# A change to a kernel

A Trainium2 kernel in raw Bass. Each change is traced through the code before it is run; then its result is given, and at the end why.

## The inputs

The reference program's inputs, by name, type and shape:

~~~text
x: float32 [4, 256, 128]
ctx_1024: float32 [4, 256, 128]
mask_BxSxS2_ik0: int32 [4, 256, 256]
L0_xattn_w_q: float32 [128, 128]
L0_xattn_w_k: float32 [128, 128]
L0_xattn_w_v: float32 [128, 128]
L0_xattn_w_o: float32 [128, 128]
L0_xattn_b_o: float32 [128]
L0_ffn_gate_w: float32 [32, 128]
L0_ffn_gate_bias: float32 [32]
L0_ffn_expert_gate: float32 [32, 64, 128]
L0_ffn_expert_up: float32 [32, 64, 128]
L0_ffn_expert_down: float32 [32, 128, 64]
L0_ffn_shared_gate: float32 [128, 128]
L0_ffn_shared_up: float32 [128, 128]
L0_ffn_shared_down: float32 [128, 128]
~~~

## The kernel

This version passes the check below. Parts that the changes do not touch are left out, as marked.

~~~python
from contextlib import ExitStack
import numpy as np
import concourse.bass as bass
from concourse import mybir
F32 = mybir.dt.float32
F32R = mybir.dt.float32r
BF16 = mybir.dt.bfloat16
I32 = mybir.dt.int32
ALU = mybir.AluOpType
ACT = mybir.ActivationFunctionType
AX = mybir.AxisListType
P = 128
B, S, D = 4, 256, 128
H, DK = 16, 8
T = B * S
NC = T // P
QC = S // P
PAIRS = H // 2
PARTS = 3
BLOCKS = 6
STACK = BLOCKS * DK
STACKM = STACK + PARTS
HALFP = P // 2
VW = 32
VSLOT = VW // 2
E, I = 32, 64
NG, GE = 4, 8
TOPK = 8
FF = E * I + 2 * I
NI = FF // P
HALF = T // 2
HC = HALF // P
MASKED = -float(2**30)
QSCALE = float(1.0 / np.sqrt(np.float32(DK)))
EPS = 1e-5
ROUTED_SCALING = 2.5
# ... lines 37 to 49 stand in the diff
        def sb_twice(first, then):
            with ExitStack() as early:
                before = [early.enter_context(nc.sbuf_tensor(*t)) for t in first]
            return before, [sb(*t) for t in then]
        def psum(name, shape, dt=F32):
            return ctx.enter_context(nc.psum_tensor(name, shape, dt))
        def sem(name):
            return ctx.enter_context(nc.semaphore(name))
        x_sb = sb("x_sb", [P, NC, D], F32)
# ... lines 59 to 61 left out
        id_sb = sb("id_sb", [P, P], F32)
        idb_sb = sb("idb_sb", [P, P], BF16)
        m_sb = sb("m_sb", [P, 2, B, QC, S], I32)
        mq_sb, mt_sb = m_sb[:, 0], m_sb[:, 1]
        biasq = sb("biasq", [P, B, QC, S], BF16)
        biast = sb("biast", [P, B, QC, S], BF16)
        top_bias = sb("top_bias", [P, NC], F32)
        any_key = sb("any_key", [P, NC], F32)
        stats = sb("stats", [P, NC, 6], F32)
        mean_var = sb("mean_var", [P, NC, 2], F32)
        vareps = sb("vareps", [P, NC], F32)
        rstd = sb("rstd", [P, NC], F32)
        rs = sb("rs", [P, NC], F32)
        minus_half = sb("minus_half", [P, NC], F32)
        xn = sb("xn", [P, NC, D], F32)
        xnT = sb("xnT", [P, T], F32)
        stack = sb("stack", [P, PAIRS, 2, T], BF16)
        vs = sb("vs", [P, NC, H, VW], F32)
        def vs_of(u):
            return vs[:, :, :, :].rearrange("p c (g u j) w -> p (c g) u j w", u=2, j=4)[:, :, u]
        top = sb("top", [P, B, QC, H], F32)
        top_rest = sb("top_rest", [P, QC, H], F32)
        ntop = sb("ntop", [P, QC, PARTS, H], BF16)
        ntopT = sb("ntopT", [PARTS * H, 2, S], BF16)
        (prob,), (gate, gu, hid, hidh, hidl) = sb_twice(
# ... lines 87 to 98 stand in the diff
        onT = sb("onT", [P, S], F32)
        stats2 = sb("stats2", [P, NC, 6], F32)
        mean_var2 = sb("mean_var2", [P, NC, 2], F32)
        vareps2 = sb("vareps2", [P, NC], F32)
        rstd2 = sb("rstd2", [P, NC], F32)
        xn2 = xn
        x1 = xnT[:, :].rearrange("p (c d) -> p c d", d=D)
        xh = sb("xh", [P, T], F32R)
        xl = sb("xl", [P, T], F32R)
        gw_sb = sb("gw_sb", [P, E], F32)
        gwh = sb("gwh", [P, E], F32R)
        gwl = sb("gwl", [P, E], F32R)
        gb_sb = sb("gb_sb", [P, E], F32)
        w_sb = sb("w_sb", [P, FF], F32)
        wgh = sb("wgh", [P, FF], F32R)
        wgl = sb("wgl", [P, FF], F32R)
        wuh = sb("wuh", [P, FF], F32R)
# ... lines 116 to 122 stand in the diff
        gscore = sb("gscore", [P, HC, 10], F32)
        gbest = sb("gbest", [P, HC, 8], F32)
        gtake = sb("gtake", [P, HC, 8], F32)
        gleft = sb("gleft", [P, HC, 10], F32)
        gmask = sb("gmask", [P, HC, NG], F32)
        cmask = sb("cmask", [P, HC, E], F32)
        ebest = sb("ebest", [P, HC, 8], F32)
        eleft = sb("eleft", [P, HC, E], F32)
# ... lines 131 to 139 stand in the diff
        o_ps = psum("o_ps", [P, 512])
        m_ps = psum("m_ps", [P, 512])
        m_psb = m_ps[:, :].bitcast(BF16)
        d_xrest, d_ctxrest = sem("loaded_x_rest"), sem("loaded_ctx_rest")
        d_x, d_wq, d_wk, d_wv, d_wo = (sem(f"loaded_{n}") for n in ("x", "wq", "wk", "wv", "wo"))
# ... lines 145 to 151 stand in the diff
        m_out = [sem(f"maxima_in_dram{b}") for b in range(B)]
        m_in = [sem(f"maxima_loaded{b}") for b in range(B)]
        pool_set = sem("pool_set")
        bo_added = sem("bo_added")
        biasq_ready = sem("biasq_ready")
        biast_ready = sem("biast_ready")
# ... lines 158 to 174 left out
        p_ready = sem("p_ready")
        pv_done = sem("pv_done")
        oT_ready = sem("oT_ready")
        m_written = sem("m_written")
        m_read = sem("m_read")
# ... lines 180 to 183 left out
        rstd2_ready = sem("rstd2_ready")
        xn2_ready = sem("xn2_ready")
        xh_ready, xl_ready = sem("xh_ready"), sem("xl_ready")
        w_rounded = sem("w_rounded")
# ... lines 188 to 196 stand in the diff
        wd_split = sem("wd_split")
        down_done = sem("down_done")
        yT_ready = sem("yT_ready")
        stored = sem("stored")
        uses = [("xnT", 0), ("xnT", 1), ("ntop", 0), ("xnT", 2), ("xnT", 3)]
        for b in range(B):
            if b == B - 1:
                uses += [("eneg", 0)]
            if b >= 1:
                uses += [("o", b - 1, 1), ("on", b - 1), ("proj", b - 1)]
# ... lines 207 to 220 stand in the diff
            return t_ps[:, 0, 0:KSPANS[i][1]]
        def q_place(b):
            return t_ps[:, 0 if b == B - 1 else 1, 0:S]
        block = ctx.enter_context(nc.Block())
        @block.sync
        def _(sp):
            xv = x.rearrange("(c p) d -> p c d", p=P)
            sp.dma_start(x_sb[:, 0:QC, :], xv[:, 0:QC, :]).then_inc(d_x, 16)
            sp.dma_start(mq_sb[:, 0, :, :], maskq[0].rearrange("(c p) k -> p c k", p=P)).then_inc(d_mq[0], 16)
            sp.dma_start(wk_sb[:, :], wkT).then_inc(d_wk, 16)
            sp.dma_start(ctxT_sb[:, 0:S], ctxT[:, 0:S]).then_inc(d_ctx, 16)
            sp.dma_start(id_sb[:, :], ident).then_inc(d_id, 16)
            sp.dma_start(wq_sb[:, :], wqT).then_inc(d_wq, 16)
            sp.dma_start(x_sb[:, QC:NC, :], xv[:, QC:NC, :]).then_inc(d_xrest, 16)
            def to_dram(which, parts, span, part, count, block, times, out):
                t0, n = span
                src = parts[:, part:part + count, t0:t0 + n]
                if times > 1:
                    src = src.broadcast_to([P, times, n])
                sp.dma_start(qk_dram[block:block + count * times, :, which, t0:t0 + n].rearrange("c r t -> r c t"),
                             src).then_inc(out, 16)
            def k_to_dram(i):
                sp.wait_ge(k_low, i + 1)
                for block, count in ((0, 3), (3, 2), (5, 1)):
                    to_dram(1, kp, KSPANS[i], 0, count, block, 1, k_out[i])
            def q_to_dram(i):
                sp.wait_ge(q_high, 2 * i + 1)
                to_dram(0, qp, QSPANS[i], 0, 1, 0, 3, q_out[i])
                sp.wait_ge(q_high, 2 * i + 2)
                to_dram(0, qp, QSPANS[i], 1, 1, 3, 2, q_out[i])
                sp.wait_ge(q_low, i + 1)
                to_dram(0, qp, QSPANS[i], 2, 1, 5, 1, q_out[i])
            def stacks_back(b):
                t0, n = QSPANS[b]
                sp.wait_ge(k_out[span_of(b)], 48)
                sp.wait_ge(q_out[b], 48)
                src = qk_dram.rearrange("c (d j p) w t -> j (c d) (p w) t", d=DK, j=2)
                for j in range(2):
                    sp.dma_start(stack[HALFP * j:HALFP * j + STACK, :, :, t0:t0 + n].rearrange("r p w t -> r (p w) t"),
                                 src[j, :, :, t0:t0 + n]).then_inc(stack_in[b], 16)
            sp.dma_start(wv_sb[:, :], wvT).then_inc(d_wv, 16)
            sp.dma_start(idb_sb[:, :], identb).then_inc(d_idb, 16)
            k_to_dram(0)
            sp.dma_start(ctxT_sb[:, S:T], ctxT[:, S:T]).then_inc(d_ctxrest, 16)
            sp.dma_start(mq_sb[:, 1, :, :], maskq[1].rearrange("(c p) k -> p c k", p=P)).then_inc(d_mq[1], 16)
# ... lines 266 to 270 left out
            for b in range(B):
                sp.wait_ge(ntopT_ready, b + 1)
                sp.dma_start(m_dram[b], ntopT[:, b % 2, :]).then_inc(m_out[b], 16)
                sp.wait_ge(m_out[b], 16)
                src = m_dram[b].rearrange("(c p j) t -> j c p t", c=PARTS, j=2)
                for j in range(2):
                    sp.dma_start(stack[HALFP * j + STACK:HALFP * j + STACKM, :, 0, b * S:(b + 1) * S],
                                 src[j]).then_inc(m_in[b], 16)
                if b == 0:
                    k_to_dram(2)
# ... lines 281 to 289 stand in the diff
            nc.gpsimd.memset(minus_half[:, :], -0.5).then_inc(pool_set, 1)
            pool.wait_ge(pool_set, 1)
            for n, (a, e) in enumerate(((0, QC), (QC, NC))):
                pool.wait_ge(var_ready, n + 1)
# ... lines 294 to 302 left out
            pool.wait_ge(biasq_ready, 2)
            for b in range(2, B):
                pool.wait_ge(d_mq[b], 16)
                nc.gpsimd.tensor_scalar(biasq[:, b, :, :], mq_sb[:, b, :, :], 0.0, MASKED,
                                        ALU.is_equal, ALU.mult).then_inc(biasq_ready, 1)
            pool.dma_start(w_sb[:, :], wgT).then_inc(d_wg, 16)
            for b in range(B):
                pool.wait_ge(d_mt[b], 16)
                nc.gpsimd.tensor_scalar(biast[:, b, :, :], mt_sb[:, b, :, :], 0.0, MASKED,
                                        ALU.is_equal, ALU.mult).then_inc(biast_ready, 1)
            pool.dma_start(bo_sb[:, :], bo.partition_broadcast(P)).then_inc(d_bo, 16)
            pool.dma_start(wo_sb[:, :], woT).then_inc(d_wo, 16)
            pool.dma_start(gw_sb[:, :], gwT).then_inc(d_gw, 16)
            pool.dma_start(gb_sb[:, :], gbias.partition_broadcast(P)).then_inc(d_gb, 16)
            pool.wait_ge(d_bo, 16)
            pool.wait_ge(xn_ready, NC)
            for c in range(NC):
                last = nc.gpsimd.tensor_tensor(xb_sb[:, c, :], x_sb[:, c, :], bo_sb[:, :], ALU.add)
            last.then_inc(bo_added, 1)
            pool.wait_ge(d_gw, 16)
            nc.gpsimd.tensor_copy(gwh[:, :], gw_sb[:, :]).then_inc(gw_split, 1)
            pool.wait_ge(gw_split, 1)
            nc.gpsimd.tensor_tensor(gwl[:, :], gw_sb[:, :], gwh[:, :].bitcast(F32), ALU.subtract).then_inc(gw_split, 1)
            def rstd2_step(b):
                pool.wait_ge(var2_ready, b + 1)
                cs = slice(QC * b, QC * b + QC)
                nc.gpsimd.tensor_tensor(rstd2[:, cs], vareps2[:, cs], minus_half[:, cs], ALU.pow).then_inc(rstd2_ready, 1)
            for r, (hi, lo) in enumerate(((wgh, wgl), (wuh, wul))):
                pool.wait_ge(w_rounded, PIECES * (r + 1))
                nc.gpsimd.tensor_tensor(lo[:, :], w_sb[:, :], hi[:, :].bitcast(F32), ALU.subtract).then_inc(w_split, 1)
                if r == 0:
                    pool.wait_ge(m_in[1], 32)
                    pool.wait_ge(w_split, 1)
                    pool.dma_start(w_sb[:, :], wuT).then_inc(d_wu, 16)
# ... lines 337 to 343 stand in the diff
            nc.gpsimd.tensor_tensor(wdl[:, :, :], wd_sb[:, :, :], wdh[:, :, :].bitcast(F32),
                                    ALU.subtract).then_inc(wd_split, 1)
            rstd2_step(2)
            for k in range(2 * NI):
# ... lines 348 to 350 left out
                nc.gpsimd.tensor_tensor(hidl[:, k % PART_RING, :], hid[:, k % 3, :],
                                        hidh[:, k % PART_RING, :].bitcast(F32), ALU.subtract).then_inc(hidl_ready, 1)
        @block.tensor
        def _(pe):
            def m_use(*key):
                n = use(*key)
                if n:
                    pe.wait_ge(m_read, n)
            def k_proj(i):
# ... lines 360 to 363 left out
                nc.tensor.matmul(k_place(i), wk_sb[:, :], ctxT_sb[:, t0:t0 + n],
                                 start=True, stop=True).then_inc(k_ps, 1)
            def x_transposes(i):
# ... lines 367 to 369 left out
                for c in range(n // P):
                    last = nc.tensor.transpose(m_ps[:, c * P:(c + 1) * P], xn[:, t0 // P + c, :], id_sb[:, :])
                last.then_inc(m_written, 1)
# ... lines 373 to 385 left out
            def v_proj(i):
                pe.wait_ge(v_ready if i else d_wv, 2 * i if i else 16)
                for c in range(4):
                    last = nc.tensor.matmul(o_ps[:, c * P:(c + 1) * P],
                                            ctxT_sb[:, (4 * i + c) * P:(4 * i + c + 1) * P], wv_sb[:, :],
                                            start=True, stop=True)
                last.then_inc(v_ps, 1)
            def scores(n):
# ... lines 394 to 398 left out
                if p == 0:
                    pe.wait_ge(biasq_ready, b + 1)
# ... lines 401 to 404 left out
                for c in range(QC):
                    for j in range(2):
                        rows = slice(HALFP * j, HALFP * j + STACK)
                        last = nc.tensor.matmul(s_ps[:, r + j, c * S:(c + 1) * S],
# ... lines 409 to 411 left out
                last.then_inc(s_ready, 1)
            def scores_t(n):
                b, p = pair_col[n]
                t0 = b * S
                if n == 0:
                    pe.wait_ge(k_rest, len(KSPANS))
                    pe.wait_ge(q_rest, B)
                    pe.wait_ge(d_ones, 32)
                if p == 0:
                    pe.wait_ge(biast_ready, b + 1)
                    pe.wait_ge(m_in[b], 32)
                def mask(j):
                    if n >= 1:
                        pe.wait_ge(p_ready, 2 * n - 1 + j)
# ... lines 426 to 445 left out
            def pv(q):
                b, g, u = q // 4, q // 2 % 2, q % 2
                pe.wait_ge(p_ready, 4 * q + 4)
# ... lines 449 to 453 left out
                for c in range(QC):
                    for j in range(4):
                        n = 2 * q + j // 2
                        last = nc.tensor.matmul(o_ps[VW * j:VW * (j + 1), g * S:(g + 1) * S],
# ... lines 458 to 460 left out
                                                skip_group_check=True)
                last.then_inc(pv_done, 1)
            def ntop_transpose(b):
                m_use("ntop", b)
                pe.wait_ge(ntop_ready, b + 1)
                for c in range(QC):
                    last = nc.tensor.transpose(m_psb[0:PARTS * H, c * P:(c + 1) * P], ntop[:, c, :, :], idb_sb[:, :])
                last.then_inc(m_written, 1)
            def o_transpose(b, half):
                m_use("o", b, half)
                pe.wait_ge(oT_ready, 2 * b + half + 1)
                for c in range(QC):
                    last = nc.tensor.transpose(m_ps[:, c * P:(c + 1) * P], oT[:, half, c * P:(c + 1) * P], id_sb[:, :])
                last.then_inc(m_written, 1)
            def on_transpose(b):
                m_use("on", b)
                pe.wait_ge(o_ready, 2 * b + 2)
                for c in range(QC):
                    last = nc.tensor.transpose(m_ps[:, c * P:(c + 1) * P], o_sb[:, QC * b + c, :], id_sb[:, :])
                last.then_inc(m_written, 1)
            def out_proj(b):
# ... lines 482 to 485 left out
                for c in range(QC):
                    last = nc.tensor.matmul(m_ps[:, c * P:(c + 1) * P], onT[:, c * P:(c + 1) * P], wo_sb[:, :],
                                            start=True, stop=True)
                last.then_inc(m_written, 1)
            def xn2_transpose(b):
                m_use("xn2T", b)
                pe.wait_ge(xn2_ready, b + 1)
                for c in range(QC):
                    last = nc.tensor.transpose(m_ps[:, c * P:(c + 1) * P], xn2[:, QC * b + c, :], id_sb[:, :])
                last.then_inc(m_written, 1)
            def logits(b):
                m_use("logit", b)
# ... lines 498 to 500 left out
                t = slice(b * S, (b + 1) * S)
                out = m_ps[0:E, 0:S]
# ... lines 503 to 505 left out
            def eneg_transpose(f):
                m_use("eneg", f)
                pe.wait_ge(eneg_ready, 2 * f + 2)
                for c in range(HC):
                    last = nc.tensor.transpose(m_ps[:, c * E:(c + 1) * E],
                                               eneg[0:E, (HC * f + c) * P:(HC * f + c + 1) * P], id_sb[0:E, 0:E])
# ... lines 512 to 521 stand in the diff
            def residual(f):
                if f == 0:
                    pe.wait_ge(oT_ready, 2 * B)
                else:
                    m_use("wT", 1)
                    pe.wait_ge(m_read, use("wT", 1) + 1)
                pe.wait_ge(x1_ready, 2 * f + 2)
                for c in range(HC):
# ... lines 530 to 539 stand in the diff
                    pe.wait_ge(w_split, 2)
                for r, (hi, lo, ready, free) in enumerate(((wgh, wgl, g_ready, gate_ready),
                                                           (wuh, wul, u_ready, gu_ready))):
                    if k >= 2:
                        pe.wait_ge(free, k - 1)
                    out = s_ps[:, 2 * r + k % 2, :]
# ... lines 546 to 574 stand in the diff
            k_proj(0)
            pe.wait_ge(d_id, 16)
            x_transposes(0)
            pe.wait_ge(d_wq, 16)
# ... lines 579 to 597 left out
            for n in range(NP):
                b, p = pair_col[n]
                if n >= 1 and n + AHEAD < NP:
# ... lines 601 to 611 left out
                    on_transpose(b - 1)
                if b >= 1 and p == 3:
                    out_proj(b - 1)
                if p == 4 and b + 1 < B:
# ... lines 616 to 631 stand in the diff
                     6: lambda: xn2_transpose(B - 1), 7: lambda: logits(B - 1), 8: lambda: eneg_transpose(1),
                     NI - 1: lambda: w_transpose(1), NI: lambda: residual(1)}
# ... lines 634 to 640 stand in the diff
        @block.scalar
        def _(act):
            def high_part(i, ps, place, span, parts, high, scale):
                t0, n = span
                act.wait_ge(ps, i + 1)
                nc.scalar.activation(parts[:, 0, t0:t0 + n], place, ACT.Copy, scale=scale).then_inc(high, 1)
            def mid_part(i, span, parts, high, rest_ready, rest):
                t0, n = span
                act.wait_ge(rest_ready, i + 1)
                nc.scalar.activation(parts[:, 1, t0:t0 + n], rest[:, 0:n], ACT.Copy).then_inc(high, 1)
            def v_copy(i):
                act.wait_ge(v_ps, i + 1)
                for u in range(2):
                    src = o_ps[:, :].rearrange("p (c u j d) -> p c u j d", u=2, j=4, d=DK)[:, :, u]
                    nc.scalar.activation(vs_of(u)[:, 8 * i:8 * i + 8, :, u * VSLOT:u * VSLOT + DK], src,
                                         ACT.Copy).then_inc(v_ready, 1)
            def xnT_copy(i):
                t0, n = QSPANS[i]
                act.wait_ge(m_written, use("xnT", i) + 1)
                nc.scalar.activation(xnT[:, t0:t0 + n], m_ps[:, 0:n], ACT.Copy).then_inc(m_read, 1)
                act.wait_ge(m_read, use("xnT", i) + 1)
                act.sem_inc(xnT_ready, 1)
            def ntopT_copy(b):
# ... lines 664 to 666 left out
                nc.scalar.activation(ntopT[:, b % 2, :], m_psb[0:PARTS * H, 0:S], ACT.Copy).then_inc(m_read, 1)
                act.wait_ge(m_read, use("ntop", b) + 1)
                act.sem_inc(ntopT_ready, 1)
            def exp(n):
                if n >= 4:
                    act.wait_ge(pv_done, (n - 4) // 2 + 1)
                for j in range(2):
                    act.wait_ge(t_ready, 2 * n + j + 1)
                    nc.scalar.activation(prob[:, n % 4, j, :, :].rearrange("p c q -> p (c q)"), t_ps[:, j, :],
                                         ACT.Exp).then_inc(p_ready, 1)
            def oT_copy(h):
                act.wait_ge(pv_done, 2 * h + 2)
                if h >= 2:
                    act.wait_ge(m_written, use("o", h // 2 - 1, h % 2) + 1)
                nc.scalar.activation(oT[:, h % 2, :], o_ps[:, h % 2 * S:(h % 2 + 1) * S], ACT.Copy).then_inc(oT_ready, 1)
            def onT_copy(b):
                act.wait_ge(m_written, use("on", b) + 1)
                nc.scalar.activation(onT[:, :], m_ps[:, 0:S], ACT.Copy).then_inc(m_read, 1)
                act.wait_ge(m_read, use("on", b) + 1)
                act.sem_inc(onT_ready, 1)
            def xh_copy(b):
                act.wait_ge(m_written, use("xn2T", b) + 1)
                nc.scalar.activation(xh[:, b * S:(b + 1) * S], m_ps[:, 0:S], ACT.Copy).then_inc(xh_ready, 1)
            def eneg_step(b):
                act.wait_ge(m_written, use("logit", b) + 1)
# ... lines 692 to 702 stand in the diff
                c = slice(i * FF // PIECES, (i + 1) * FF // PIECES)
                nc.scalar.activation((wgh, wuh)[r][:, c], w_sb[:, c], ACT.Copy).then_inc(w_rounded, 1)
            def silu(k):
                act.wait_ge(g_ready, k + 1)
# ... lines 707 to 709 left out
            def hidden_high(k):
                act.wait_ge(hid_ready, k + 1)
                if k >= PART_RING:
                    act.wait_ge(down_done, k - PART_RING + 1)
                nc.scalar.activation(hidh[:, k % PART_RING, :], hid[:, k % 3, :], ACT.Copy).then_inc(hidh_ready, 1)
            def wd_high(i):
                if i == 0:
# ... lines 717 to 719 left out
                    act.wait_ge(d_wd, 16)
                c = slice(i * FF // PIECES, (i + 1) * FF // PIECES)
                nc.scalar.activation(wdh[:, :, :].rearrange("p c d -> p (c d)")[:, c],
                                     wd_sb[:, :, :].rearrange("p c d -> p (c d)")[:, c], ACT.Copy).then_inc(wd_split, 1)
            def y_copy(f):
                act.wait_ge(down_done, (f + 1) * NI)
                bank = o_ps if f == 0 else m_ps
                nc.scalar.activation(yT[:, f * HALF:(f + 1) * HALF], bank[:, :], ACT.Copy).then_inc(yT_ready, 1)
            def k_high_part(i):
                high_part(i, k_ps, k_place(i), KSPANS[i], kp, k_high, 1.0)
            def k_mid_part(i):
                mid_part(i, KSPANS[i], kp, k_high, k_rest, rest_k)
# ... lines 732 to 748 left out
            for j in range(2):
                act.dma_start(stack[HALFP * j + STACK:HALFP * j + STACKM, :, 1, :],
                              ones.rearrange("c (p t) -> c p t", p=PAIRS)).then_inc(d_ones, 16)
# ... lines 752 to 760 left out
            for n in range(NP):
# ... lines 762 to 768 left out
                    w_high(1, n - 12)
                if 16 <= n < 16 + PIECES:
                    wd_high(n - 16)
                if b >= 1 and p == 2:
# ... lines 773 to 787 stand in the diff
                    silu(k)
                hidden_high(k - 1)
                if k in steps:
                    steps[k]()
            y_copy(1)
        @block.vector
        def _(dve):
            chain = [0]
            def link(ins):
                chain[0] += 1
                ins.then_inc(dve_step, 1)
                dve.wait_ge(dve_step, chain[0])
            def bias_q(b):
                dve.wait_ge(d_mq[b], 16)
                link(nc.vector.tensor_scalar(biasq[:, b, :, :], mq_sb[:, b, :, :], 0.0, MASKED,
                                             ALU.is_equal, ALU.mult))
                dve.sem_inc(biasq_ready, 1)
            def keys_left(b):
                if b >= 2:
                    dve.wait_ge(biasq_ready, b + 1)
                cs = slice(QC * b, QC * b + QC)
                link(nc.vector.tensor_reduce(top_bias[:, cs], biasq[:, b, :, :], AX.X, ALU.max))
                link(nc.vector.tensor_scalar(any_key[:, cs], top_bias[:, cs], MASKED, None, ALU.is_gt))
            def moments(a, e, src, st, mv, ve, ready):
                for c in range(a, e):
                    last = nc.vector.bn_stats(st[:, c, :], src[:, c, :])
                link(last)
                for c in range(a, e):
                    last = nc.vector.bn_aggr(mv[:, c, :], st[:, c, :])
                link(last)
                nc.vector.tensor_scalar(ve[:, a:e], mv[:, a:e, 1], EPS, None, ALU.add).then_inc(ready, 1)
            def normalise(i):
# ... lines 820 to 822 left out
                for c in range(a, e):
                    nc.vector.tensor_scalar(xn[:, c, :], x_sb[:, c, :], mean_var[:, c, 0:1], rs[:, c:c + 1],
                                            ALU.subtract, ALU.mult).then_inc(xn_ready, 1)
            def rest_step(i, place, span, parts, high, rest_ready, rest, scale):
                t0, n = span
                dve.wait_ge(high, 2 * i + 1)
                nc.vector.scalar_tensor_tensor(out=rest[:, 0:n], in0=place, scalar=scale,
                                               in1=parts[:, 0, t0:t0 + n], op0=ALU.mult,
                                               op1=ALU.subtract).then_inc(rest_ready, 1)
            def low_step(i, span, parts, high, rest_ready, rest, low):
# ... lines 833 to 835 left out
                nc.vector.tensor_tensor(parts[:, 2, t0:t0 + n], rest[:, 0:n], parts[:, 1, t0:t0 + n],
                                        ALU.subtract).then_inc(low, 1)
# ... lines 838 to 844 left out
            def minus_top(b):
# ... lines 846 to 852 left out
                nc.vector.tensor_tensor(ntop[:, :, 2, :], top_rest[:, :, :], ntop[:, :, 1, :],
                                        ALU.subtract).then_inc(ntop_ready, 1)
            def divide(b, half):
# ... lines 856 to 860 left out
                link(nc.vector.tensor_tensor(dst.rearrange("q c (h d) -> q c h d", d=DK), src[:, :, :, 0:DK],
                                             zinv[:, :, :].unsqueeze(3).broadcast_to([P, QC, H // 2, DK]), ALU.mult))
                dve.sem_inc(m_read, 1)
                dve.sem_inc(o_ready, 1)
            def x1_add(b):
                dve.wait_ge(m_written, use("proj", b) + 1)
                if b == 0:
                    dve.wait_ge(bo_added, 1)
                cs = slice(QC * b, QC * b + QC)
                link(nc.vector.tensor_tensor(x1[:, cs, :], m_ps[:, 0:S].rearrange("p (c d) -> p c d", c=QC),
                                             xb_sb[:, cs, :], ALU.add))
                dve.sem_inc(m_read, 1)
                dve.sem_inc(x1_ready, 1)
            def x1_moments(b):
                moments(QC * b, QC * b + QC, x1, stats2, mean_var2, vareps2, var2_ready)
            def normalise2(b):
                dve.wait_ge(rstd2_ready, b + 1)
                for c in range(QC * b, QC * b + QC):
                    last = nc.vector.tensor_scalar(xn2[:, c, :], x1[:, c, :], mean_var2[:, c, 0:1],
                                                   rstd2[:, c:c + 1], ALU.subtract, ALU.mult)
                last.then_inc(xn2_ready, 1)
            def xl_step(b):
                dve.wait_ge(xh_ready, b + 1)
                t = slice(b * S, (b + 1) * S)
                link(nc.vector.tensor_tensor(xl[:, t], m_ps[:, 0:S], xh[:, t].bitcast(F32), ALU.subtract))
                dve.sem_inc(m_read, 1)
                dve.sem_inc(xl_ready, 1)
# ... lines 888 to 894 stand in the diff
                        dve.wait_ge(d_gb, 16)
                        dve.wait_ge(pool_set, 2)
                    link(nc.vector.tensor_scalar(wfin[:, cs, :], m_ps[:, 0:HC * E].rearrange("p (c e) -> p c e", c=HC),
                                                 1.0, None, ALU.add))
                    dve.sem_inc(m_read, 1)
                    link(nc.vector.reciprocal(score[:, cs, :], wfin[:, cs, :]))
                    link(nc.vector.tensor_tensor(choice[:, cs, :], score[:, cs, :],
                                                 gb_sb[:, :].unsqueeze(1).broadcast_to([P, HC, E]), ALU.add))
                def best_of_groups():
                    for c in chunks:
                        for g in range(NG):
                            last = nc.vector.max(gtop[:, c, g, :], choice[:, c, g * GE:(g + 1) * GE])
                    link(last)
                def group_scores():
                    link(nc.vector.tensor_tensor(gscore[:, cs, 0:NG], gtop[:, cs, :, 0], gtop[:, cs, :, 1], ALU.add))
                    for c in chunks:
                        last = nc.vector.max(gbest[:, c, :], gscore[:, c, :])
                    link(last)
                    link(nc.vector.tensor_copy(gtake[:, cs, 0:2], gbest[:, cs, 0:2]))
                def chosen_groups():
                    for c in chunks:
                        last = nc.vector.match_replace(gleft[:, c, :], gtake[:, c, :], gscore[:, c, :], TAKEN)
                    link(last)
                    link(nc.vector.tensor_scalar(gmask[:, cs, :], gleft[:, cs, 0:NG], TAKEN, None, ALU.is_equal))
                    link(nc.vector.tensor_tensor(cmask[:, cs, :].rearrange("p c (g e) -> p c g e", e=GE),
                                                 choice[:, cs, :].rearrange("p c (g e) -> p c g e", e=GE),
                                                 gmask[:, cs, :].unsqueeze(3).broadcast_to([P, HC, NG, GE]), ALU.mult))
                def chosen_experts():
                    for c in chunks:
                        last = nc.vector.max(ebest[:, c, :], cmask[:, c, :])
                    link(last)
                    for c in chunks:
                        last = nc.vector.match_replace(eleft[:, c, :], ebest[:, c, :], cmask[:, c, :], TAKEN)
                    link(last)
                def chosen_scores():
# ... lines 930 to 964 stand in the diff
                low_step(i, KSPANS[i], kp, k_high, k_rest, rest_k, k_low)
            def q_rest_step(i):
                rest_step(i, q_place(i), QSPANS[i], qp, q_high, q_rest, rest_q[:, i % 2, :], QSCALE)
            def q_low_step(i):
                low_step(i, QSPANS[i], qp, q_high, q_rest, rest_q[:, i % 2, :], q_low)
# ... lines 970 to 977 left out
            moments(QC, NC, x_sb, stats, mean_var, vareps, var_ready)
# ... lines 979 to 997 left out
            keys_left(3)
            normalise(3)
            row_max(PAIRS + 1)
            q_rest_step(3)
# ... lines 1002 to 1008 stand in the diff
                    row_max(n + AHEAD)
                    if (n + AHEAD) % PAIRS == PAIRS - 1:
                        minus_top((n + AHEAD) // PAIRS)
                if b >= 1 and p == 1:
# ... lines 1013 to 1022 left out
                if b == B - 1:
                    for i in first_routing.get(p, ()):
                        routing(0)[i]()
            steps = {2: lambda: divide(B - 1, 1), 4: lambda: x1_add(B - 1), 5: lambda: x1_moments(B - 1),
                     6: lambda: normalise2(B - 1), 7: lambda: xl_step(B - 1)}
            steps.update({NI - 8 + n: step for n, step in enumerate(routing(1))})
            for k in range(2 * NI):
# ... lines 1030 to 1032 left out
_OUT = "outT"
def kernel(**inputs):
    import ml_dtypes
    import concourse.bacc as bacc
    from concourse.bass_utils import run_bass_kernel_spmd
    a = {k: np.asarray(v) for k, v in inputs.items()}
    bf = ml_dtypes.bfloat16
    def in_turn(w):
# ... lines 1041 to 1050 stand in the diff
        "wqT": by_feature(a["L0_xattn_w_q"]),
        "wkT": by_feature(a["L0_xattn_w_k"]),
        "wvT": in_turn(a["L0_xattn_w_v"]).T,
        "woT": a["L0_xattn_w_o"].T,
# ... lines 1055 to 1057 left out
        "gwT": a["L0_ffn_gate_w"].T,
        "gbias": a["L0_ffn_gate_bias"],
        "wgT": np.concatenate([a["L0_ffn_expert_gate"].reshape(E * I, D), a["L0_ffn_shared_gate"]]).T,
        "wuT": np.concatenate([a["L0_ffn_expert_up"].reshape(E * I, D), a["L0_ffn_shared_up"]]).T,
        "wdT": np.concatenate([a["L0_ffn_expert_down"].transpose(0, 2, 1).reshape(E * I, D),
# ... lines 1063 to 1069 stand in the diff
    nc = bacc.Bacc("TRN2", target_bir_lowering=False, num_devices=1)
# ... lines 1071 to 1077 stand in the diff
    return r.results[0][_OUT].T.reshape(B, S, D)
~~~

## The check

Each version is built for the chip and then run in the instruction-level simulator with its race detector on. The run must end, and the outputs must be finite and agree with the reference within bounds. A version can fail by a data race, a semaphore race, a deadlock, NaN or inf, wrong values, a read of memory that it has not written, or a refusal by the build. The simulator fills memory that was never written with NaN and refuses most reads of bytes that still belong to an earlier tile.

## Change 1, to the kernel above

~~~diff
--- before.py
+++ after.py
@@ -37,13 +37,14 @@
 FILL = -3.0e38
 TAKEN = 3.0e38
 PART_RING = 4
+WB_RING = 3
 LAG = 2
 PIECES = 4
 AHEAD = 12
 KSPANS = [(0, S), (S, S), (2 * S, 2 * S)]
 QSPANS = [(b * S, S) for b in range(B)]
 def build(nc, x, ctxT, wqT, wkT, wvT, woT, bo, maskq, maskT, gwT, gbias, wgT, wuT, wdT,
-          ident, identb, sel, ones, qk_dram, m_dram, outT):
+          ident, identb, ones, qk_dram, m_dram, w_dram, outT):
     with ExitStack() as ctx:
         def sb(name, shape, dt):
             return ctx.enter_context(nc.sbuf_tensor(name, shape, dt))
@@ -87,12 +88,12 @@
             [("prob", [P, 4, 2, QC, S], F32)],
             [("gate", [P, 3, HALF], F32), ("gu", [P, 2, HALF], F32), ("hid", [P, 3, HALF], F32),
              ("hidh", [P, PART_RING, HALF], F32R), ("hidl", [P, PART_RING, HALF], F32R)])
-        (ctxT_sb, qp, kp, rest_q, rest_k, wq_sb, wk_sb, wv_sb), (wdh, wdl, eneg, wparts) = sb_twice(
+        (ctxT_sb, qp, kp, rest_q, rest_k, wq_sb, wk_sb, wv_sb), (wdh, wdl, eneg, wfin) = sb_twice(
             [("ctxT_sb", [P, T], F32), ("qp", [P, PARTS, T], BF16), ("kp", [P, PARTS, T], BF16),
              ("rest_q", [P, 2, S], F32), ("rest_k", [P, HALF], F32),
              ("wq_sb", [P, P], F32), ("wk_sb", [P, P], F32), ("wv_sb", [P, P], F32)],
             [("wdh", [P, NI, D], F32R), ("wdl", [P, NI, D], F32R), ("eneg", [P, T], F32),
-             ("wparts", [P, NC, PARTS, E], BF16)])
+             ("wfin", [P, HC, E], F32)])
         oT = sb("oT", [P, 2, S], F32)
         zinv = sb("zinv", [P, QC, H // 2], F32)
         o_sb = sb("o_sb", [P, NC, D], F32)
@@ -116,7 +117,7 @@
         wul = sb("wul", [P, FF], F32R)
         m_flat = m_sb[:, :, :, :, :].rearrange("p a b c k -> p (a b c k)")
         wd_sb = m_flat[:, 0:FF].bitcast(F32).rearrange("p (c d) -> p c d", d=D)
-        sel_sb = m_flat[0:PARTS * E, FF:FF + (NI - 1) * P // 2].bitcast(BF16)
+        wb_sb = m_flat[:, FF:FF + WB_RING * HALF].bitcast(F32).rearrange("p (n t) -> p n t", n=WB_RING)
         score = sb("score", [P, HC, E], F32)
         choice = sb("choice", [P, HC, E], F32)
         gtop = sb("gtop", [P, HC, NG, 8], F32)
@@ -131,9 +132,7 @@
         wsel = sb("wsel", [P, HC, E], F32)
         wsum = sb("wsum", [P, HC], F32)
         winv = sb("winv", [P, HC], F32)
-        wfin = sb("wfin", [P, HC, E], F32)
-        wrest = sb("wrest", [P, HC, E], F32)
-        wT = sb("wT", [PARTS * E, T], BF16)
+        w_rows = eneg
         yT = x_sb[:, :, :].rearrange("p c d -> p (c d)")
         s_ps = psum("s_ps", [P, 4, 512])
         t_ps = psum("t_ps", [P, 2, 512])
@@ -145,7 +144,7 @@
         d_ctx, d_id, d_idb, d_bo = (sem(f"loaded_{n}") for n in ("ctx", "ident", "identb", "bo"))
         d_mq = [sem(f"loaded_maskq{b}") for b in range(B)]
         d_mt = [sem(f"loaded_maskT{b}") for b in range(B)]
-        d_gw, d_gb, d_wg, d_wu, d_wd, d_sel, d_ones = (sem(f"loaded_{n}") for n in ("gw", "gb", "wg", "wu", "wd", "sel", "ones"))
+        d_gw, d_gb, d_wg, d_wu, d_wd, d_ones = (sem(f"loaded_{n}") for n in ("gw", "gb", "wg", "wu", "wd", "ones"))
         q_out = [sem(f"q_parts_in_dram{b}") for b in range(B)]
         k_out = [sem(f"k_parts_in_dram{i}") for i in range(len(KSPANS))]
         stack_in = [sem(f"stacks_loaded{b}") for b in range(B)]
@@ -188,9 +187,11 @@
         w_split = sem("w_split")
         gw_split = sem("gw_split")
         eneg_ready = sem("eneg_ready")
-        wparts_ready = sem("wparts_ready")
-        wT_ready = sem("wT_ready")
-        g_ready, u_ready, wb_ready = sem("g_ready"), sem("u_ready"), sem("wb_ready")
+        wfin_ready = sem("wfin_ready")
+        w_rows_ready = sem("w_rows_ready")
+        w_out = [sem(f"routing_in_dram{f}") for f in range(2)]
+        wb_in = [sem(f"routing_loaded{n}") for n in range(WB_RING)]
+        g_ready, u_ready = sem("g_ready"), sem("u_ready")
         gate_ready = sem("gate_ready")
         gu_ready = sem("gu_ready")
         hid_ready, hidh_ready, hidl_ready = sem("hid_ready"), sem("hidh_ready"), sem("hidl_ready")
@@ -207,14 +208,21 @@
             if b + 1 < B:
                 uses += [("ntop", b + 1)]
             uses += [("o", b, 0)]
+            if b == B - 1:
+                uses += [("wT", 0)]
             if b >= 1:
                 uses += [("xn2T", b - 1), ("logit", b - 1)]
-        uses += [("wT", 0), ("o", B - 1, 1), ("on", B - 1), ("proj", B - 1), ("xn2T", B - 1), ("logit", B - 1),
+        uses += [("o", B - 1, 1), ("on", B - 1), ("proj", B - 1), ("xn2T", B - 1), ("logit", B - 1),
                  ("eneg", 1), ("wT", 1)]
         def use(*key):
             return uses.index(tuple(key))
         pair_col = [(b, p) for b in range(B) for p in range(PAIRS)]
         NP = len(pair_col)
+        def chunk_of(k):
+            f, i = divmod(k, NI)
+            c = (i - f) % NI
+            return f, c, (f * (NI - 1) + c if c < NI - 1 else None)
+        step_of = {chunk_of(k)[2]: k for k in range(2 * NI)}
         def span_of(b):
             return min(b, len(KSPANS) - 1)
         def k_place(i):
@@ -281,9 +289,25 @@
                     for late in range(2, B):
                         q_to_dram(late)
                         stacks_back(late)
-            for f in range(2):
+            def store(f):
                 sp.wait_ge(yT_ready, f + 1)
                 sp.dma_start(outT[:, f * HALF:(f + 1) * HALF], yT[:, f * HALF:(f + 1) * HALF]).then_inc(stored, 16)
+            sp.wait_ge(biasq_ready, B)
+            sp.wait_ge(biast_ready, B)
+            for f in range(2):
+                sp.wait_ge(w_rows_ready, f + 1)
+                sp.dma_start(w_dram[f], w_rows[0:E, f * HALF:(f + 1) * HALF]).then_inc(w_out[f], 16)
+                sp.wait_ge(w_out[f], 16)
+                for c in range(NI - 1):
+                    n = f * (NI - 1) + c
+                    if n >= WB_RING:
+                        sp.wait_ge(hid_ready, step_of[n - WB_RING] + 1)
+                    if (f, c) == (1, 6):
+                        store(0)
+                    sp.dma_start(wb_sb[:, n % WB_RING, :],
+                                 w_dram[f, 2 * c:2 * c + 2, :].unsqueeze(1).broadcast_to([2, I, HALF])
+                                 ).then_inc(wb_in[n % WB_RING], 16)
+            store(1)
             sp.wait_ge(stored, 32)
         @block.gpsimd
         def _(pool):
@@ -337,7 +361,6 @@
                     pool.wait_ge(biasq_ready, B)
                     pool.wait_ge(biast_ready, B)
                     pool.dma_start(wd_sb[:, :, :], wdT.rearrange("(c p) d -> p c d", p=P)).then_inc(d_wd, 16)
-                    pool.dma_start(sel_sb, sel).then_inc(d_sel, 16)
                     rstd2_step(0)
             rstd2_step(1)
             pool.wait_ge(wd_split, PIECES)
@@ -512,10 +535,9 @@
                 last.then_inc(m_written, 1)
             def w_transpose(f):
                 m_use("wT", f)
-                pe.wait_ge(wparts_ready, f + 1)
+                pe.wait_ge(wfin_ready, f + 1)
                 for c in range(HC):
-                    last = nc.tensor.transpose(m_psb[0:PARTS * E, c * P:(c + 1) * P],
-                                               wparts[:, HC * f + c, :, :], idb_sb[:, :])
+                    last = nc.tensor.transpose(m_ps[0:E, c * P:(c + 1) * P], wfin[:, c, :], id_sb[:, :])
                 last.then_inc(m_written, 1)
             def y_bank(f):
                 return o_ps if f == 0 else m_ps
@@ -530,10 +552,10 @@
                     nc.tensor.matmul(y_bank(f)[:, c * P:(c + 1) * P], x1[:, HC * f + c, :], id_sb[:, :],
                                      start=(c == 0), stop=False, skip_group_check=True)
             def gate_up(k):
-                f, i = divmod(k, NI)
+                f, c, _ = chunk_of(k)
                 t = slice(f * HALF, (f + 1) * HALF)
-                w = slice(i * P, (i + 1) * P)
-                if i == 0:
+                w = slice(c * P, (c + 1) * P)
+                if k % NI == 0:
                     pe.wait_ge(xl_ready, 2 * f + 2)
                 if k == 0:
                     pe.wait_ge(top_ready, NP)
@@ -546,29 +568,16 @@
                     nc.tensor.matmul(out, hi[:, w], xh[:, t], start=True, stop=False)
                     nc.tensor.matmul(out, hi[:, w], xl[:, t], start=False, stop=False)
                     nc.tensor.matmul(out, lo[:, w], xh[:, t], start=False, stop=True).then_inc(ready, 1)
-            def spread(k):
-                f, i = divmod(k, NI)
-                if i == NI - 1:
-                    return
-                if k == 0:
-                    pe.wait_ge(p_ready, 2 * NP)
-                    pe.wait_ge(d_sel, 16)
-                if i == 0:
-                    pe.wait_ge(wT_ready, f + 1)
-                if k >= 2:
-                    pe.wait_ge(hid_ready, k - 1)
-                nc.tensor.matmul(t_ps[:, k % 2, :], sel_sb[:, i * P:(i + 1) * P], wT[:, f * HALF:(f + 1) * HALF],
-                                 start=True, stop=True).then_inc(wb_ready, 1)
             def down(k):
-                f, i = divmod(k, NI)
+                f, c, _ = chunk_of(k)
                 pe.wait_ge(hidh_ready, k + 1)
                 if k == 0:
                     pe.wait_ge(wd_split, PIECES + 1)
                 out, h, l = y_bank(f)[:, :], hidh[:, k % PART_RING, :], hidl[:, k % PART_RING, :]
-                nc.tensor.matmul(out, wdh[:, i, :], h, start=False, stop=False, skip_group_check=True)
-                nc.tensor.matmul(out, wdl[:, i, :], h, start=False, stop=False, skip_group_check=True)
+                nc.tensor.matmul(out, wdh[:, c, :], h, start=False, stop=False, skip_group_check=True)
+                nc.tensor.matmul(out, wdl[:, c, :], h, start=False, stop=False, skip_group_check=True)
                 pe.wait_ge(hidl_ready, k + 1)
-                nc.tensor.matmul(out, wdh[:, i, :], l, start=False, stop=(i == NI - 1),
+                nc.tensor.matmul(out, wdh[:, c, :], l, start=False, stop=(k % NI == NI - 1),
                                  skip_group_check=True).then_inc(down_done, 1)
             pe.wait_ge(d_wk, 16)
             pe.wait_ge(d_ctx, 16)
@@ -616,16 +625,15 @@
                     ntop_transpose(b + 1)
                 if p == 5:
                     o_transpose(b, 0)
+                if (b, p) == (B - 1, 6):
+                    w_transpose(0)
                 if b >= 1 and p == 6:
                     xn2_transpose(b - 1)
                 if b >= 1 and p == 7:
                     logits(b - 1)
             gate_up(0)
             pv(NP // 2 - 1)
-            w_transpose(0)
             gate_up(1)
-            spread(0)
-            spread(1)
             residual(0)
             o_transpose(B - 1, 1)
             steps = {2: lambda: on_transpose(B - 1), 3: lambda: out_proj(B - 1),
@@ -634,7 +642,6 @@
             for k in range(2, 2 * NI + LAG):
                 if k < 2 * NI:
                     gate_up(k)
-                    spread(k)
                 down(k - LAG)
                 if k in steps:
                     steps[k]()
@@ -692,11 +699,11 @@
                 nc.scalar.activation(eneg[0:E, b * S:(b + 1) * S], m_ps[0:E, 0:S], ACT.Exp, scale=-1.0).then_inc(m_read, 1)
                 act.wait_ge(m_read, use("logit", b) + 1)
                 act.sem_inc(eneg_ready, 1)
-            def wT_copy(f):
+            def w_rows_copy(f):
                 act.wait_ge(m_written, use("wT", f) + 1)
-                nc.scalar.activation(wT[:, f * HALF:(f + 1) * HALF], m_psb[0:PARTS * E, 0:HALF], ACT.Copy).then_inc(m_read, 1)
+                nc.scalar.activation(w_rows[0:E, f * HALF:(f + 1) * HALF], m_ps[0:E, 0:HALF], ACT.Copy).then_inc(m_read, 1)
                 act.wait_ge(m_read, use("wT", f) + 1)
-                act.sem_inc(wT_ready, 1)
+                act.sem_inc(w_rows_ready, 1)
             def w_high(r, i):
                 if i == 0:
                     act.wait_ge((d_wg, d_wu)[r], 16)
@@ -773,15 +780,16 @@
                     onT_copy(b - 1)
                 if p == 4 and b + 1 < B:
                     ntopT_copy(b + 1)
+                if (b, p) == (B - 1, 6):
+                    w_rows_copy(0)
                 if b >= 1 and p == 6:
                     xh_copy(b - 1)
                 if b >= 1 and p == 7:
                     eneg_step(b - 1)
             silu(0)
             oT_copy(NP // 4 - 1)
-            wT_copy(0)
             steps = {2: lambda: onT_copy(B - 1), 6: lambda: xh_copy(B - 1), 7: lambda: eneg_step(B - 1),
-                     NI - 1: lambda: wT_copy(1)}
+                     NI - 1: lambda: w_rows_copy(1)}
             steps[NI + LAG] = lambda: y_copy(0)
             for k in range(1, 2 * NI + 1):
                 if k < 2 * NI:
@@ -888,7 +896,6 @@
             def routing(f):
                 cs = slice(0, HC)
                 chunks = range(HC)
-                parts = wparts[:, HC * f:HC * f + HC]
                 def scores_step():
                     dve.wait_ge(m_written, use("eneg", f) + 1)
                     if f == 0:
@@ -930,35 +937,31 @@
                     link(nc.vector.scalar_tensor_tensor(out=wsel[:, cs, :], in0=eleft[:, cs, :], scalar=TAKEN,
                                                         in1=score[:, cs, :], op0=ALU.is_equal, op1=ALU.mult))
                     link(nc.vector.tensor_reduce(wsum[:, cs], wsel[:, cs, :], AX.X, ALU.add))
+                def weights():
                     link(nc.vector.tensor_scalar(wsum[:, cs], wsum[:, cs], 1e-20, None, ALU.add))
                     link(nc.vector.reciprocal(winv[:, cs], wsum[:, cs]))
-                def weights():
-                    link(nc.vector.scalar_tensor_tensor(out=wfin[:, cs, :], in0=wsel[:, cs, :], scalar=ROUTED_SCALING,
-                                                        in1=winv[:, cs].unsqueeze(2).broadcast_to([P, HC, E]),
-                                                        op0=ALU.mult, op1=ALU.mult))
-                    link(nc.vector.tensor_copy(parts[:, :, 0, :], wfin[:, cs, :]))
-                    link(nc.vector.tensor_tensor(wrest[:, cs, :], wfin[:, cs, :], parts[:, :, 0, :], ALU.subtract))
-                def weight_parts():
-                    link(nc.vector.tensor_copy(parts[:, :, 1, :], wrest[:, cs, :]))
-                    nc.vector.tensor_tensor(parts[:, :, 2, :], wrest[:, cs, :], parts[:, :, 1, :],
-                                            ALU.subtract).then_inc(wparts_ready, 1)
+                    nc.vector.scalar_tensor_tensor(out=wfin[:, cs, :], in0=wsel[:, cs, :], scalar=ROUTED_SCALING,
+                                                   in1=winv[:, cs].unsqueeze(2).broadcast_to([P, HC, E]),
+                                                   op0=ALU.mult, op1=ALU.mult).then_inc(wfin_ready, 1)
                 return [scores_step, best_of_groups, group_scores, chosen_groups, chosen_experts, chosen_scores,
-                        weights, weight_parts]
+                        weights]
             def hidden(k):
-                f, i = divmod(k, NI)
+                _, _, n = chunk_of(k)
+                if k == 0:
+                    dve.wait_ge(pv_done, NP // 2)
                 dve.wait_ge(gate_ready, k + 1)
                 dve.wait_ge(u_ready, k + 1)
                 if k >= 3:
                     dve.wait_ge(hidl_ready, k - 2)
-                routed = i < NI - 1
+                routed = n is not None
                 dst = gu[:, k % 2, :] if routed else hid[:, k % 3, :]
                 nc.vector.tensor_tensor(dst, s_ps[:, 2 + k % 2, :], gate[:, k % 3, :], ALU.mult).then_inc(gu_ready, 1)
                 dve.wait_ge(gu_ready, k + 1)
                 if not routed:
                     dve.sem_inc(hid_ready, 1)
                     return
-                dve.wait_ge(wb_ready, f * (NI - 1) + i + 1)
-                nc.vector.tensor_tensor(hid[:, k % 3, :], t_ps[:, k % 2, :], gu[:, k % 2, :], ALU.mult).then_inc(hid_ready, 1)
+                dve.wait_ge(wb_in[n % WB_RING], 16 * (n // WB_RING + 1))
+                nc.vector.tensor_tensor(hid[:, k % 3, :], wb_sb[:, n % WB_RING, :], gu[:, k % 2, :], ALU.mult).then_inc(hid_ready, 1)
             def k_rest_step(i):
                 rest_step(i, k_place(i), KSPANS[i], kp, k_high, k_rest, rest_k, 1.0)
             def k_low_step(i):
@@ -1002,7 +1005,7 @@
             row_max(PAIRS + 2)
             q_low_step(3)
             row_max(PAIRS + 3)
-            first_routing = {0: (0, 1), 1: (2, 3), 2: (4, 5), 4: (6,), 6: (7,)}
+            first_routing = {0: (0, 1), 1: (2, 3), 2: (4,), 4: (5, 6)}
             for n in range(NP):
                 b, p = pair_col[n]
                 if n + AHEAD < NP:
@@ -1041,10 +1044,6 @@
         return w.reshape(2, 4, 2, DK, D).transpose(0, 2, 1, 3, 4).reshape(D, D)
     def by_feature(w):
         return in_turn(w).reshape(PAIRS, 2, DK, D).transpose(3, 2, 1, 0).reshape(D, D)
-    select = np.zeros((PARTS, E, NI - 1, 2, I), bf)
-    for i in range(NI - 1):
-        for j in range(2):
-            select[:, 2 * i + j, i, j, :] = 1
     arrays = {
         "x": a["x"].reshape(T, D),
         "ctxT": a["ctx_1024"].reshape(T, D).T,
@@ -1063,7 +1062,6 @@
                                a["L0_ffn_shared_down"].T]),
         "ident": np.eye(P, dtype=np.float32),
         "identb": np.eye(P).astype(bf),
-        "sel": select.reshape(PARTS * E, (NI - 1) * P),
         "ones": np.ones((PARTS, PAIRS * T), bf),
     }
     arrays = {f"in_{k}": np.ascontiguousarray(v) for k, v in arrays.items()}
@@ -1071,7 +1069,8 @@
     args = [nc.dram_tensor(k, v.shape, mybir.dt.from_np(v.dtype), kind="ExternalInput").ap()
             for k, v in arrays.items()]
     scratch = [nc.dram_tensor("qk_blocks", [BLOCKS, P, 2, T], BF16, kind="Internal").ap(),
-               nc.dram_tensor("maxima", [B, PARTS * H, S], BF16, kind="Internal").ap()]
+               nc.dram_tensor("maxima", [B, PARTS * H, S], BF16, kind="Internal").ap(),
+               nc.dram_tensor("routing", [2, E, HALF], F32, kind="Internal").ap()]
     out = nc.dram_tensor(_OUT, [D, T], F32, kind="ExternalOutput").ap()
     build(nc, *args, *scratch, out)
     r = run_bass_kernel_spmd(nc, [arrays], core_ids=[0])
~~~

### Trace

1. Hunks in order.
   - Constants: `WB_RING = 3`; `build` loses `sel` and gains `w_dram`.
   - `sb_twice`: `wfin` [P,4,32] F32 takes the place of `wparts`.
   - `m_flat`: `wb_sb` takes the place of `sel_sb`.
   - `wrest` and `wT` go; `w_rows = eneg`.
   - Semaphores: `d_sel`, `wparts_ready`, `wT_ready` and `wb_ready` go; `wfin_ready`, `w_rows_ready`, two `w_out` and three `wb_in` come.
   - `uses`: `("wT", 0)` moves in front of `("xn2T", 2)`. `chunk_of` and `step_of` are new.
   - SP: DMAs through `w_dram` into the ring. Pool: the `sel` load goes.
   - PE: fp32 `w_transpose`, `spread` removed, `gate_up` and `down` reindexed, `w_transpose(0)` at (3,6).
   - ACT: `w_rows_copy`. DVE: seven routing steps, `hidden` reads `wb_sb`.
   - Host: `sel` goes, the `routing` DRAM tensor comes.

2. Arguments. `arrays` ends in ident, identb, ones; scratch is qk_blocks, maxima, routing. The signature ends `ident, identb, ones, qk_dram, m_dram, w_dram, outT`. The positions agree.

3. Where does `wfin` lie? The first set takes 4096+6144+6144+2048+2048+512+512+512 = 22016 B. In the second set wdh is 0..8704, wdl ..17408, eneg ..21504, wfin ..22016. If packed, `wfin` covers `wv_sb`. Its first writer is `scores_step` of routing(0), behind `m_written` for `("eneg", 0)`, a PE increment long after `v_proj`. The Trainium skill's TensorE page says matmuls complete in program order, so the reads are over.

4. Ring bytes: `m_flat` has 2·4·2·256 = 4096 int32. wd uses 0..2175 and `wb_sb` 2176..3711, inside the maskT part. SP's `wait_ge(biast_ready, B)` covers Pool's four reads of it; `biasq_ready` reaches 4 from two DVE and two Pool increments. No overlap with wd.

5. `uses` against issue order, b=3: eneg 0, o(2,1), on 2, proj 2, o(3,0), wT 0, xn2T 2, logit 2. PE issues `o_transpose(3,0)` at p=5, then at p=6 `w_transpose(0)` and `xn2_transpose(2)`, then `logits(2)`. They match. The tail o(3,1), on, proj, xn2T, logit, eneg 1, wT 1 is unchanged.

6. Can the same-iteration pair at p=6 deadlock? `xn2_transpose(2)` needs ACT's `w_rows_copy(0)` in iteration 30, after `exp(30)`. That needs `scores_t(30)`. Its call is in the left-out lines; the printed rest of the PE loop body holds no such call and neither does the code after the loop, so at the latest it precedes `w_transpose` in iteration 30. `exp(30)` also needs pv_done 14, which `oT_copy(6)` needed for p=5 already. `w_transpose(0)` needs `wfin_ready` from DVE at p=4 (`4: (5, 6)`) and `m_read` from divide(3,0), which `xn2_transpose(2)` needed before. No cycle shows.

7. Transposes: `wfin[:, c, :]` is [128,32], out [32,128], four of them filling 512 fp32 columns: one 2 KiB bank. PE writes the input dtype, fp32. ACT copies [0:32, 0:512] after `m_written`. All operands are legal.

8. `w_rows` is eneg. Copy 0 writes columns 0..511, read by `eneg_transpose(0)`; the `m_written` wait is on a later PE instruction. `eneg_step(2)` and (3) write 512..1023, clear of the DMA source. Copy 1 comes after `eneg_transpose(1)` likewise.

9. `weights` chain: the sum add and the reciprocal are linked; the last op increments `wfin_ready`. Next `wfin` writer: `scores_step` of routing(1), behind eneg 1, which follows `w_transpose(0)` on PE. Steps for f=1 fall at 9..15 and PE's `w_transpose(1)` at 16. The count of seven agrees with `first_routing` indices 0..6.

10. Waits lost with `spread`: `p_ready` 64, `d_sel`, `wT_ready`, `hid_ready`. Gate/gu/hid lie over prob (6144+4096+6144 = 16384 B). `pv(15)` reads slots 2 and 3, bytes 8192..16383; hid starts at 10240 and gu[1] at 8192. Is DVE still held until that read ends? `if k == 0: dve.wait_ge(pv_done, NP // 2)` waits for all 16 pv, before the first gu write. Gate (0..6143) lies over slots 0 and 1, last read by `pv(14)`, which PE issues in the loop ahead of `gate_up(0)`. `silu(0)` waits `g_ready` from that.

11. `chunk_of`: k=0 → c 0, n 0; k=15 → n 15; k=16 → c 16, None; k=17 → c (0−1)%17=16, None; k=18 → c 0, n 16; k=33 → c 15, n 31. Every chunk appears once per half. Weight slices in `gate_up` and `down` use c; in `down` stop follows k: `stop=(k % NI == NI - 1)`. The sums agree.

12. Ring: n=0,1,2 go at once. n=3 waits hid_ready 1; n=16 waits step_of[13]+1 = 14; n=19 waits 18+1 = 19; n=31 waits step_of[28]=30, 31. `hidden` increments once per k, unrouted ones too. Slot 0: n=0 wait 16, n=3 wait 32, n=30 wait 176. A slot's next DMA is issued only after its consumer waited, so one DMA per semaphore is in flight, as the Trainium skill's DMA page advises.

13. SP progress: n=16 waits `w_rows_ready` 2, from ACT at k=16 after PE k=16; that needs hidden up to about k=15, whose n≤15 loads do not depend on it. `store(0)` before n=22 waits `yT_ready` 1: ACT step 19 after down_done 17, needing nothing past n=21. No cycle.

14. DRAM: the store to `w_dram[f]` is followed by `wait_ge(w_out[f], 16)`, closing the read after write. Rows 2c and 2c+1, each repeated 64 times, are the experts of chunk c, since E·I is ordered by expert.

15. Shape of that load: destination [128,512], source [2,64,512]; both 65536 elements in the same order. The other printed DMAs match shapes dimension for dimension. Does the builder require equal shapes? The Trainium skill does not say; it only derives k from the slowest dims (gcd of 128 and 2, so two engines), which is slow but legal. The destination partitions come from dim 0 and a source may repeat. This stays the main uncertainty.

16. DVE's second product reads `wb_sb` and `gu`, both from partition 0, fp32; legal. Semaphores grow by three; SBUF shrinks.

17. Weighing: no printed line shows a race, a cycle or a wrong index. The riskiest new access is the ring refill of `wb_sb`, closed by `sp.wait_ge(hid_ready, step_of[n - WB_RING] + 1)` with the `wb_in` count. What remains is a build refusal of the unequal DMA shapes. The forecast is a pass.

Verdict before the run: it passes the check (chance of passing: 77 in 100).

### Result

The version passed the check.

## Why change 1 passed

A near version failed with a data race:

~~~text
RaceCondition: Single-core race (core 0)
WRITE(hid) without proper synchronization with prior op READ(prob) which is PE instruction #608, but this WRITE is only synchronized with PE instructions through #606.
Prior Instruction I-1170 :  PE Matmult out=[dt.float32@o_ps_set+16640:[[512, 32], [1, 256]]] in=[dt.float32@prob_set+2560:[[4096, 128], [1, 256]], dt.float32@vs_set+3488:[[4096, 128], [1, 32]]] start_tensor_calc=False stop_tensor_calc=False tile_size=(128, 32) tile_position=(0, 32) 
[cut]
~~~

From that version to this one:

~~~diff
--- before.py
+++ after.py
@@ -948,4 +948,6 @@
             def hidden(k):
                 _, _, n = chunk_of(k)
+                if k == 0:
+                    dve.wait_ge(pv_done, NP // 2)
                 dve.wait_ge(gate_ready, k + 1)
                 dve.wait_ge(u_ready, k + 1)
~~~

The riskiest place is `hid`, which shares bytes with `prob`. `gate` and `gu` take 6144 + 4096 bytes, so `hid[:, 0, :]` starts at byte 10240, element 2560. That is `prob` slot 2, j = 1, which `pv(15)` reads.

`gate_up(0)` is issued before `pv(NP // 2 - 1)`, so at k = 0 `gate_ready` and `u_ready` say nothing about `pv(15)`. In the passing kernel `dve.wait_ge(wb_ready, ...)` closed this: `spread(0)` stood after `pv(15)` on the in-order PE. The change removes that wait, and the `wb_in` wait, through the DMA and `w_rows_ready`, reaches on PE no further than `w_transpose(0)`, which now stands ahead of `pv(15)`.

`if k == 0: dve.wait_ge(pv_done, NP // 2)` replaces it: all 16 `pv` calls have ended before DVE writes `gu` or `hid`.

The near version lacks only those two lines. Its message names `WRITE(hid)` against PE `#608`, which reads `prob_set+2560`, and says the write is synchronised only through `#606`. `tile_position=(0, 32)` and the element offset fit the j = 1 matmul of `pv(15)`; `#606` is likely the end of `gate_up(0)`. The deciding rule, that an engine's write over bytes that another engine reads needs a wait reaching the last such read, comes from the message and the code.

The trace in hindsight. Step 10 decided it: it asked whether DVE is held until `pv(15)` has read slots 2 and 3, and closed that with `dve.wait_ge(pv_done, NP // 2)`. The near run confirms the hazard at byte 10240, the address the step gave for `hid`.

Step 6 rests partly on left-out lines, for the calls of `scores_t` and `divide`, as does step 10 for the loop's `pv(14)` call. Step 15 left open whether the builder takes a [128,512] destination with a [2,64,512] source; the pass settles that for this builder. It also settles, in the simulator, the step 6 and step 13 doubts about a cycle. The two-engine spread of that load is not run on a chip.

To carry over. When a change replaces a matmul's semaphore with a DMA's, list what the old semaphore also ordered through the PE's program order, and check every buffer that reuses an earlier buffer's bytes for a wait on the last reader.
